# A change to a kernel

A Trainium2 kernel in raw Bass. Each change is traced through the code before it is run; then its result is given, and at the end why.

## The kernel

This version passes the check below.

~~~python
from contextlib import ExitStack
import concourse.bass as bass
from concourse import mybir
from concourse.alu_op_type import AluOpType as ALU
P = 128
F32 = mybir.dt.float32
BF16 = mybir.dt.bfloat16
I32 = mybir.dt.int32
U32 = mybir.dt.uint32
ACT = mybir.ActivationFunctionType
AX_X = mybir.AxisListType.X
LN_EPS = 1e-5
def adaln_moe_kernel(nc, x, ids, w1rw, w2b2, lang_vecs, shared_w, expert_w, out):
    S, B, H = x.shape
    A1, L, _ = w2b2.shape
    A = A1 - 1
    E = expert_w.shape[1]
    K2 = 2
    FF = K2 * P
    T = B * S
    assert S == P and H == P and shared_w.shape[1] == 2 * FF + K2 * H
    GROUPS = 2
    GB = B // GROUPS
    OVER = (T - P) // P
    TILES = E + OVER
    RARE = 4
    FIRST, KEPT, USED = 0, E, 2 * E
    AGAIN = 2 * E + 1
    ALL = AGAIN + E
    COUNT = ALL + 1
    ROW = H + 1
    NO_TOKEN = 4 * T
    slots_x = nc.dram_tensor("slots_x", (TILES * P, ROW), F32, kind="Internal").ap()
    out_rows = out.rearrange("b s h -> (b s) h")
    with ExitStack() as ctx:
        def sb(name, shape, dt=F32):
            return ctx.enter_context(nc.sbuf_tensor(name, shape, dt))
        def sem(name):
            return ctx.enter_context(nc.semaphore(name))
        bank = [ctx.enter_context(nc.psum_tensor(f"bank{i}", [P, 512], F32)) for i in range(8)]
        ident = sb("ident", [P, P])
        tri = sb("tri", [P, P], BF16)
        ones = sb("ones", [P, P], BF16)
        rev = sb("rev", [P, E])
        home = sb("home", [P, E])
        from_first = sb("from_first", [E, ALL], BF16)
        from_all = sb("from_all", [E, E + 1], BF16)
        behind = sb("behind", [1, E], BF16)
        thresholds = sb("thresholds", [E, OVER])
        bounds = sb("bounds", [1, OVER, E - 1])
        steps = sb("steps", [1, OVER])
        warm = sb("warm", [P, P], BF16)
        eps = sb("eps", [P, 1])
        lang_no = sb("lang_no", [P, 1])
        empty_row = sb("empty_row", [P, ROW])
        x_tok = sb("x_tok", [P, B, H])
        ids_sb = sb("ids_sb", [L, B], I32)
        w1_rw = sb("w1_rw", [P, L * A + E])
        w1_all = w1_rw[:, 0:L * A].rearrange("p (l a) -> p l a", l=L)
        rw = w1_rw[:, L * A:L * A + E]
        w2_all = sb("w2_all", [A + 1, L, H])
        vec_rows = sb("vec_rows", [L, A + 2 * H])
        sh_w = sb("sh_w", [P, 2 * FF + K2 * H])
        ex_w = sb("ex_w", [P, E, 2 * FF + K2 * H])
        lang_hot = sb("lang_hot", [L, B])
        params = sb("params", [P, 3 * B])
        w1_sel = sb("w1_sel", [P, B, A])
        xT = sb("xT", [P, B, S])
        hT = sb("hT", [A + 1, B, S])
        stats = sb("stats", [P, B, 6])
        mv = sb("mv", [P, B, 2])
        std = sb("std", [P, B])
        rstd = sb("rstd", [P, B])
        z_bias = sb("z_bias", [P, B])
        z = sb("z", [P, B, H])
        nT = sb("nT", [P, B, S])
        top = sb("top", [P, B])
        half_tanh = sb("half_tanh", [P, B])
        score = sb("score", [P, B])
        is_top = sb("is_top", [P, B, E])
        ranked = sb("ranked", [P, B, E])
        first = sb("first", [P, B])
        hot = sb("hot", [P, B, E], BF16)
        over_k = sb("over_k", [E, OVER])
        over_n = sb("over_n", [E, GROUPS], BF16)
        home_hot = sb("home_hot", [P, B, E])
        near = sb("near", [P, B, E])
        at_home = sb("at_home", [P, B, E])
        at_near = sb("at_near", [P, GB, E])
        beyond = sb("beyond", [P, GB, E])
        far = sb("far", [P, GB, E])
        at_last = sb("at_last", [P, B, E])
        place_hot = sb("place_hot", [P, B, E])
        table = sb("table", [P, AGAIN])
        slot = sb("slot", [P, B], U32)
        starts = sb("starts", [1, E])
        starts_kept = sb("starts_kept", [1, E])
        past = sb("past", [1, OVER, 2, E - 1])
        past_sum = sb("past_sum", [1, OVER])
        own = sb("own", [1, OVER])
        over_ex_f = sb("over_ex_f", [1, OVER])
        over_size = sb("over_size", [1, 1], I32)
        over_ex = sb("over_ex", [1, OVER], I32)
        x_rows = sb("x_rows", [P, B, ROW])
        sg = sb("sg", [P, 2, 512])
        hs = sb("hs", [P, K2, T])
        r_rows = sb("r_rows", [P, B, H])
        slot_x = sb("slot_x", [P, TILES, ROW])
        exT = sb("exT", [P, 2, P])
        eg = sb("eg", [P, 2, FF])
        eh = sb("eh", [P, 3, FF])
        ehT = sb("ehT", [P, 2, K2, P])
        y = sb("y", [P, TILES, H])
        x_in = [sem(f"x_in{i}") for i in range(GROUPS)]
        ids_in, vec_in, w1_in, w2_in = sem("ids_in"), sem("vec_in"), sem("w1_in"), sem("w2_in")
        sh_in, ex_in = sem("sh_in"), sem("ex_in")
        pool_const, dve_const, warm_set = sem("pool_const"), sem("dve_const"), sem("warm_set")
        lang_hot_done, params_ps, params_done = sem("lang_hot_done"), sem("params_ps"), sem("params_done")
        w1_even, w1_odd = sem("w1_even"), sem("w1_odd")
        xT_ps, xT_act, xT_dve = sem("xT_ps"), sem("xT_act"), sem("xT_dve")
        hT_ps, hT_act, hT_dve, v_ps = sem("hT_ps"), sem("hT_act"), sem("hT_dve"), sem("v_ps")
        stats_done, mv_done, std_done = sem("stats_done"), sem("mv_done"), sem("std_done")
        rstd_done, z_bias_done = sem("rstd_done"), sem("z_bias_done")
        z_act, z_dve, zT_ps, nT_act, nT_dve = sem("z_act"), sem("z_dve"), sem("zT_ps"), sem("nT_act"), sem("nT_dve")
        logits_ps, top_done, tanh_done, score_done = sem("logits_ps"), sem("top_done"), sem("tanh_done"), sem("score_done")
        is_top_done, ranked_done, first_done, hot_done = sem("is_top_done"), sem("ranked_done"), sem("first_done"), sem("hot_done")
        score_pool = sem("score_pool")
        count_ps, over_n_done, pos_ps, shift_ps = sem("count_ps"), sem("over_n_done"), sem("pos_ps"), sem("shift_ps")
        home_hot_done, place_hot_done, at_home_done = sem("home_hot_done"), sem("place_hot_done"), sem("at_home_done")
        table_done, near_done, at_near_done = sem("table_done"), sem("near_done"), sem("at_near_done")
        beyond_done, far_done, at_last_done, slot_done = sem("beyond_done"), sem("far_done"), sem("at_last_done"), sem("slot_done")
        starts_step, over_ex_done = sem("starts_step"), sem("over_ex_done")
        n_ps, scaled = sem("n_ps"), sem("scaled")
        fill_x, x_out, r_out = sem("fill_x"), sem("x_out"), sem("r_out")
        sg_ps, su_ps, sg_done, hs_done = sem("sg_ps"), sem("su_ps"), sem("sg_done"), sem("hs_done")
        sd_ps, r_done = sem("sd_ps"), sem("r_done")
        PIECES = [(E, E + 1), (E + 1, E + RARE), (0, 3), (3, E), (E + RARE, TILES)]
        slot_x_in = [sem(f"slot_x_in{i}") for i in range(len(PIECES))]
        class Run:
            def __init__(self, name, tiles):
                self.tiles = tiles
                self.n = len(tiles)
                self.over = sum(t >= E for t in tiles)
                self.exT_ps, self.exT_done = sem(f"{name}_exT_ps"), sem(f"{name}_exT_done")
                self.gu_ps, self.eg_done, self.eh_done = sem(f"{name}_gu_ps"), sem(f"{name}_eg_done"), sem(f"{name}_eh_done")
                self.ehT_ps, self.ehT_done = sem(f"{name}_ehT_ps"), sem(f"{name}_ehT_done")
                self.y_ps, self.y_done, self.y_out = sem(f"{name}_y_ps"), sem(f"{name}_y_done"), sem(f"{name}_y_out")
        rare = Run("rare", list(range(E + RARE, TILES)))
        main = Run("main", list(range(E, E + RARE)) + list(range(E)))
        def rare_in_use(engine):
            engine.wait_ge(over_ex_done, 2)
            return engine.value_load(over_size[0:1, 0:1], min_val=0, max_val=P * OVER) > P * RARE
        def piece_of(j):
            return next(i for i, (a, b) in enumerate(PIECES) if a <= j < b)
        WARM, VEC = 4, 5
        N_ROWS, NUM, TABLE = 6, 2, 3
        X_T = (0, 1, 0, 0)
        SH_BANKS = [(0, 1), (7, 5)]
        SH_Y = (4, 6, 2, 7)
        EX_X, EX_GU, EX_H, EX_Y = (2, 5), (0, 1), (4, 7), (3, 6)
        def pair(g, odd):
            return slice(g * GB + odd, (g + 1) * GB, 2)
        PAIRS = (0, 2, 1, 3, 4, 6, 5, 7)
        def pair_no(b):
            return 2 * (b // GB) + b % 2 + 1
        def h_place(b):
            at = (b % GB) // 2
            return bank[6 + b % 2][0:A, at * S:(at + 1) * S]
        def v_place(b):
            at = (b % GB) // 2
            return bank[(2, 3, 4, 5)[2 * (b // GB) + b % 2]][:, at * H:(at + 1) * H]
        def z_place(b):
            return bank[(0, 1, 6, 7, 7, 5, 4, 2)[b]][:, 0:S]
        numbers_ps = bank[NUM][:, 0:GB * E]
        def sh_y_place(b):
            return bank[SH_Y[b % len(SH_Y)]][:, 0:H]
        HT_ACT = (0, 2, 4, 6, 5, 7)
        HT_DVE = (1, 3)
        NT_DVE = (0, 4, 6)
        NT_ACT = (1, 2, 3, 5, 7)
        def relu_done(b):
            return (hT_dve, HT_DVE.index(b) + 1) if b in HT_DVE else (hT_act, HT_ACT.index(b) + 1)
        Z_ORDER = (0, 1, 2, 3, 4, 6, 5, 7)
        def zT_ready(b):
            return zT_ps, Z_ORDER.index(b) + 1
        def z_done(b):
            return (z_act if b % 2 else z_dve, b // 2 + 1)
        def nT_done(b):
            return (nT_dve, NT_DVE.index(b) + 1) if b in NT_DVE else (nT_act, NT_ACT.index(b) + 1)
        def load_numbers(engine, row, n, high):
            values = []
            for i in range(0, n, 4):
                regs = [engine.alloc_register(f"{row.name}_{k}") for k in range(i, min(i + 4, n))]
                engine.reg_load(regs, row[0:1, i:i + len(regs)])
                values += [engine.snap(r, min_val=0, max_val=high) for r in regs]
            return values
        block = ctx.enter_context(nc.Block())
        @block.sync
        def _(sp):
            sp.dma_start(x_tok[:, 0:GB, :], x[:, 0:GB, :]).then_inc(x_in[0], 16)
            sp.dma_start(vec_rows[:], lang_vecs).then_inc(vec_in, 16)
            sp.dma_start(w2_all[:], w2b2).then_inc(w2_in, 16)
            sp.dma_start(sh_w[:], shared_w).then_inc(sh_in, 16)
            sp.wait_ge(dve_const, 3)
            sp.dma_start(slots_x.rearrange("(j p) w -> p j w", p=P),
                         empty_row[:].unsqueeze(1).to_broadcast([P, TILES, ROW])).then_inc(fill_x, 16)
            sp.dma_start(ex_w[:, 0:E // 2, :], expert_w[:, 0:E // 2, :]).then_inc(ex_in, 16)
            sp.dma_start(ex_w[:, E // 2:E, :], expert_w[:, E // 2:E, :]).then_inc(ex_in, 16)
            sp.wait_ge(x_out, 16 * B)
            for i, (a, b) in enumerate(PIECES):
                sp.dma_start(slot_x[:, a:b, :], slots_x[a * P:b * P, :].rearrange("(j p) w -> p j w", p=P)
                             ).then_inc(slot_x_in[i], 16)
            for g in range(GROUPS):
                sp.wait_ge(r_done, (g + 1) * GB)
                sp.dma_start(out[g * GB:(g + 1) * GB].rearrange("b s h -> s b h"), r_rows[:, g * GB:(g + 1) * GB, :]
                             ).then_inc(r_out, 16)
            sp.wait_ge(slot_x_in[-1], 16)
            with sp.If(rare_in_use(sp)):
                sp.wait_ge(rare.y_out, 16 * rare.n)
            sp.wait_ge(main.y_out, 16 * main.n)
        @block.gpsimd
        def _(pool):
            nc.gpsimd.memset(ident[:], 0.0).then_inc(pool_const, 1)
            pool.wait_ge(pool_const, 1)
            nc.gpsimd.affine_select(out=ident[:], in_=ident[:], compare_op=ALU.not_equal, fill=1.0, base=0,
                                    pattern=[[-1, P]], channel_multiplier=1).then_inc(pool_const, 1)
            nc.gpsimd.iota(lang_no[:], [[0, 1]], base=0, channel_multiplier=1,
                           allow_small_or_imprecise_dtypes=True).then_inc(pool_const, 1)
            pool.wait_ge(ids_in, 16)
            lang = load_numbers(nc.gpsimd, ids_sb, B, L - 1)
            pool.wait_ge(w1_in, 16)
            for b in range(0, B, 2):
                nc.gpsimd.tensor_copy(w1_sel[:, b:b + 1, :], w1_all[:, bass.ds(lang[b], 1), :]).then_inc(w1_even, 1)
            nc.gpsimd.memset(tri[:], 1.0).then_inc(pool_const, 1)
            nc.gpsimd.memset(from_first[:, FIRST:E], float(P)).then_inc(pool_const, 1)
            nc.gpsimd.memset(from_first[:, KEPT:KEPT + E], 0.0).then_inc(pool_const, 1)
            nc.gpsimd.memset(from_first[:, USED:USED + 1], float(P)).then_inc(pool_const, 1)
            nc.gpsimd.memset(from_first[:, AGAIN:ALL], -float(P)).then_inc(pool_const, 1)
            nc.gpsimd.memset(from_all[:], float(P)).then_inc(pool_const, 1)
            pool.wait_ge(pool_const, 9)
            nc.gpsimd.affine_select(out=tri[:], in_=tri[:], compare_op=ALU.is_gt, fill=0.0, base=0,
                                    pattern=[[1, P]], channel_multiplier=-1).then_inc(pool_const, 1)
            nc.gpsimd.affine_select(out=from_first[:, FIRST:E], in_=from_first[:, FIRST:E], compare_op=ALU.is_gt,
                                    fill=0.0, base=0, pattern=[[1, E]], channel_multiplier=-1).then_inc(pool_const, 1)
            nc.gpsimd.affine_select(out=from_first[:, KEPT:KEPT + E], in_=from_first[:, KEPT:KEPT + E],
                                    compare_op=ALU.not_equal, fill=float(P), base=0, pattern=[[1, E]],
                                    channel_multiplier=-1).then_inc(pool_const, 1)
            nc.gpsimd.affine_select(out=from_first[:, AGAIN:ALL], in_=from_first[:, AGAIN:ALL], compare_op=ALU.is_gt,
                                    fill=float(P), base=0, pattern=[[1, E]], channel_multiplier=-1).then_inc(pool_const, 1)
            pool.wait_ge(pool_const, 13)
            nc.gpsimd.affine_select(out=from_first[:, AGAIN:ALL], in_=from_first[:, AGAIN:ALL],
                                    compare_op=ALU.not_equal, fill=0.0, base=0, pattern=[[1, E]],
                                    channel_multiplier=-1).then_inc(pool_const, 1)
            nc.gpsimd.affine_select(out=from_all[:], in_=from_all[:], compare_op=ALU.is_gt, fill=0.0, base=0,
                                    pattern=[[1, E + 1]], channel_multiplier=-1).then_inc(pool_const, 1)
            nc.gpsimd.iota(rev[:], [[-1, E]], base=E, channel_multiplier=0,
                           allow_small_or_imprecise_dtypes=True).then_inc(pool_const, 1)
            nc.gpsimd.iota(home[:], [[P, E]], base=0, channel_multiplier=0,
                           allow_small_or_imprecise_dtypes=True).then_inc(pool_const, 1)
            nc.gpsimd.iota(behind[:], [[-P, E]], base=P * (E - 1), channel_multiplier=0,
                           allow_small_or_imprecise_dtypes=True).then_inc(pool_const, 1)
            nc.gpsimd.iota(thresholds[:], [[P, OVER]], base=P, channel_multiplier=0,
                           allow_small_or_imprecise_dtypes=True).then_inc(pool_const, 1)
            nc.gpsimd.iota(bounds[:], [[P, OVER], [-P, E - 1]], base=P * (E - 2), channel_multiplier=0,
                           allow_small_or_imprecise_dtypes=True).then_inc(pool_const, 1)
            nc.gpsimd.iota(steps[:], [[P, OVER]], base=0, channel_multiplier=0,
                           allow_small_or_imprecise_dtypes=True).then_inc(pool_const, 1)
            nc.gpsimd.iota(x_rows[:, :, H].bitcast(I32), [[P, B]], base=0, channel_multiplier=1).then_inc(pool_const, 1)
            pool.wait_ge(tanh_done, 1)
            nc.gpsimd.tensor_scalar(score[:, 0:GB], half_tanh[:, 0:GB], 0.5, 0.5, ALU.mult, ALU.add
                                    ).then_inc(score_pool, 1)
            pool.wait_ge(pool_const, 22)
            pool.wait_ge(fill_x, 16)
            for b in range(B):
                pool.wait_ge(slot_done, b // GB + 1)
                pool.wait_ge(scaled, b + 1)
                nc.gpsimd.indirect_dma_start(
                    out=slots_x, out_offset=bass.IndirectOffsetOnAxis(ap=slot[:, b:b + 1], axis=0),
                    in_=x_rows[:, b, :], in_offset=None).then_inc(x_out, 16)
            def tiles_out(run):
                pool.wait_ge(r_out, 16 * GROUPS)
                for i, tile in enumerate(run.tiles):
                    pool.wait_ge(slot_x_in[piece_of(tile)], 16)
                    pool.wait_ge(run.y_done, i + 1)
                    nc.gpsimd.indirect_dma_start(
                        out=out_rows,
                        out_offset=bass.IndirectOffsetOnAxis(ap=slot_x[:, tile, H:H + 1].bitcast(U32), axis=0),
                        in_=y[:, tile, :], in_offset=None, bounds_check=T - 1, oob_is_err=False,
                        compute_op=ALU.add).then_inc(run.y_out, 16)
            with nc.gpsimd.If(rare_in_use(nc.gpsimd)):
                tiles_out(rare)
            tiles_out(main)
        @block.tensor
        def _(pe):
            def keep_warm(bk, n, blocks=4):
                for _ in range(n):
                    nc.tensor.matmul(bank[bk][:, 0:blocks * P], warm[:], warm[:].unsqueeze(1).to_broadcast([P, blocks, P]),
                                     start=True, stop=True)
            def turn_tokens(g):
                pe.wait_ge(x_in[g], 16)
                for b in range(g * GB, (g + 1) * GB):
                    half = 2 * g + (b % GB) // 2
                    at = b % 2 if g == 0 else b % GB
                    last = nc.tensor.transpose(bank[X_T[half]][:, at * S:(at + 1) * S], x_tok[:, b, :], ident[:])
                    if b % 2:
                        last.then_inc(xT_ps, 1)
            def start_v(g):
                for odd in range(2):
                    nc.tensor.matmul(bank[2 + 2 * g + odd][:, 0:2 * H], ident[:], x_tok[:, pair(g, odd), :],
                                     start=True, stop=False, skip_group_check=True)
            def adapter_down(g):
                for b in PAIRS[g * GB:(g + 1) * GB]:
                    if g:
                        pe.wait_ge(xT_act, 2)
                    else:
                        pe.wait_ge(xT_act if b < 2 else xT_dve, 1)
                    pe.wait_ge(w1_odd if b % 2 else w1_even, b // 2 + 1)
                    last = nc.tensor.matmul(h_place(b), w1_sel[:, b, :], xT[:, b, :], start=True, stop=True)
                    if b % GB >= 2:
                        last.then_inc(hT_ps, 1)
            def adapter_up(b):
                pe.wait_ge(*relu_done(b))
                last = nc.tensor.matmul(v_place(b), hT[:, b, :], w2_all[:, bass.ds(lang[b], 1), :], start=False,
                                        stop=(b % GB >= 2), skip_group_check=True)
                if b % GB >= 2:
                    last.then_inc(v_ps, 1)
            def turn_z(b):
                pe.wait_ge(*z_done(b))
                if b == 5:
                    pe.wait_ge(*z_done(7))
                if b == 7:
                    pe.wait_ge(place_hot_done, 1)
                nc.tensor.transpose(z_place(b), z[:, b, :], ident[:]).then_inc(zT_ps, 1)
            pe.wait_ge(warm_set, 1)
            keep_warm(WARM, 4)
            pe.wait_ge(ids_in, 16)
            lang = load_numbers(nc.tensor, ids_sb, B, L - 1)
            keep_warm(WARM, 3)
            pe.wait_ge(pool_const, 2)
            turn_tokens(0)
            start_v(0)
            pe.wait_ge(vec_in, 16)
            pe.wait_ge(lang_hot_done, 1)
            nc.tensor.matmul(bank[VEC][0:A, 0:B], vec_rows[:, 0:A], lang_hot[:], start=True, stop=True)
            nc.tensor.matmul(bank[VEC][:, B:2 * B], vec_rows[:, A:A + H], lang_hot[:], start=True, stop=True)
            nc.tensor.matmul(bank[VEC][:, 2 * B:3 * B], vec_rows[:, A + H:A + 2 * H], lang_hot[:], start=True, stop=True
                             ).then_inc(params_ps, 1)
            adapter_down(0)
            turn_tokens(1)
            pe.wait_ge(w2_in, 16)
            pe.wait_ge(dve_const, 1)
            for b in PAIRS[0:GB]:
                adapter_up(b)
            adapter_down(1)
            pe.wait_ge(params_done, 2)
            start_v(1)
            for b in PAIRS[GB:B]:
                adapter_up(b)
            keep_warm(1, 2)
            for b in range(GB):
                turn_z(b)
            def router(g):
                for b in range(g * GB, (g + 1) * GB):
                    pe.wait_ge(*nT_done(b))
                for b in range(g * GB, (g + 1) * GB):
                    last = nc.tensor.matmul(numbers_ps[:, (b % GB) * E:(b % GB + 1) * E], nT[:, b, :], rw,
                                            start=True, stop=True)
                last.then_inc(logits_ps, 1)
            def shared_up(i, u, first=0, end=GB):
                g, k = i // K2, i % K2
                if i >= 2:
                    pe.wait_ge(hs_done, i - 1)
                last = nc.tensor.matmul(bank[SH_BANKS[k][u]][:, first * S:end * S],
                                        sh_w[:, u * FF + k * P:u * FF + (k + 1) * P],
                                        nT[:, g * GB + first:g * GB + end, :], start=True, stop=True)
                if end == GB:
                    last.then_inc(su_ps if u else sg_ps, 1)
            def shared_down(b):
                pe.wait_ge(hs_done, K2 * (b // GB + 1))
                if b == 2:
                    pe.wait_ge(place_hot_done, 2)
                if b == 3:
                    pe.wait_ge(sg_done, 2 * K2)
                if b >= len(SH_Y):
                    pe.wait_ge(r_done, b - len(SH_Y) + 1)
                for k in range(K2):
                    last = nc.tensor.matmul(sh_y_place(b), hs[:, k, b * S:(b + 1) * S],
                                            sh_w[:, 2 * FF + k * H:2 * FF + (k + 1) * H],
                                            start=(k == 0), stop=(k == K2 - 1))
                last.then_inc(sd_ps, 1)
            def turn_n(g):
                if g:
                    pe.wait_ge(scaled, GB)
                for b in range(g * GB, (g + 1) * GB):
                    last = nc.tensor.transpose(bank[N_ROWS][:, (b % GB) * H:(b % GB + 1) * H], nT[:, b, :], ident[:])
                last.then_inc(n_ps, 1)
            def count(g):
                pe.wait_ge(hot_done, g + 1)
                for b in range(g * GB, (g + 1) * GB):
                    last = nc.tensor.matmul(bank[TABLE][0:E, COUNT:COUNT + 1], hot[:, b, :], ones[:, 0:1],
                                            start=False, stop=False, skip_group_check=True)
                last.then_inc(count_ps, 1)
            def places(g):
                at = numbers_ps
                nc.tensor.matmul(at, tri[:], hot[:, g * GB:(g + 1) * GB, :], start=True, stop=False,
                                 skip_group_check=True)
                for b in range((g + 1) * GB - 1):
                    after = max(b + 1, g * GB) - g * GB
                    last = nc.tensor.matmul(at[:, after * E:GB * E], ones[:],
                                            hot[:, b:b + 1, :].to_broadcast([P, GB - after, E]),
                                            start=False, stop=(b == (g + 1) * GB - 2), skip_group_check=True)
                last.then_inc(pos_ps, 1)
            keep_warm(TABLE, 2)
            router(0)
            turn_n(0)
            pe.wait_ge(sh_in, 16)
            shared_up(0, 0, 0, 2)
            pe.wait_ge(pool_const, 22)
            pe.wait_ge(dve_const, 4)
            nc.tensor.matmul(bank[TABLE][:, FIRST:FIRST + E], ones[0:1, :], behind[:], start=True, stop=False,
                             skip_group_check=True)
            count(0)
            places(0)
            pe.wait_ge(over_n_done, 1)
            nc.tensor.matmul(bank[TABLE][:, 0:ALL], over_n[:, 0:1].to_broadcast([E, P]), from_first[:], start=False, stop=False,
                             skip_group_check=True).then_inc(shift_ps, 1)
            shared_up(0, 0, 2, 4)
            shared_up(0, 1)
            for b in Z_ORDER[GB:B]:
                turn_z(b)
            router(1)
            turn_n(1)
            shared_up(1, 0)
            pe.wait_ge(table_done, 1)
            count(1)
            places(1)
            shared_up(1, 1, 0, 2)
            pe.wait_ge(over_n_done, 2)
            nc.tensor.matmul(bank[TABLE][:, AGAIN:ALL + 1], over_n[:, 1:2].to_broadcast([E, P]), from_all[:], start=False,
                             stop=True, skip_group_check=True).then_inc(shift_ps, 1)
            shared_up(1, 1, 2, 4)
            for i in range(K2, 2 * K2):
                shared_up(i, 0)
                shared_up(i, 1)
            pe.wait_ge(scaled, B)
            for b in range(B):
                shared_down(b)
            rare_used = rare_in_use(nc.tensor)
            expert = load_numbers(nc.tensor, over_ex, OVER, E - 1)
            def expert_tiles(run, expert):
                def turn_x(i):
                    pe.wait_ge(slot_x_in[piece_of(run.tiles[i])], 16)
                    if i >= 2:
                        pe.wait_ge(run.exT_done, i - 1)
                    nc.tensor.transpose(bank[EX_X[i % 2]][:, 0:P], slot_x[:, run.tiles[i], 0:H], ident[:]
                                        ).then_inc(run.exT_ps, 1)
                def gate_up(i):
                    pe.wait_ge(run.exT_done, i + 1)
                    if i >= 2:
                        pe.wait_ge(run.eh_done, i - 1)
                    if i < run.over:
                        last = nc.tensor.matmul(bank[EX_GU[i % 2]][:], exT[:, i % 2, :],
                                                ex_w[:, bass.ds(expert[i], 1), 0:2 * FF], start=True, stop=True)
                    else:
                        for k in range(2 * K2):
                            last = nc.tensor.matmul(bank[EX_GU[i % 2]][:, k * P:(k + 1) * P],
                                                    ex_w[:, expert[i], k * P:(k + 1) * P], exT[:, i % 2, :],
                                                    start=True, stop=True)
                    last.then_inc(run.gu_ps, 1)
                def turn_h(i):
                    pe.wait_ge(run.eh_done, i + 1)
                    if i >= 2:
                        pe.wait_ge(run.ehT_done, i - 1)
                    for k in range(K2):
                        last = nc.tensor.transpose(bank[EX_H[i % 2]][:, k * P:(k + 1) * P],
                                                   eh[:, i % 3, k * P:(k + 1) * P], ident[:])
                    last.then_inc(run.ehT_ps, 1)
                def down(i):
                    if i < run.over:
                        pe.wait_ge(run.ehT_done, i + 1)
                    else:
                        pe.wait_ge(run.eh_done, i + 1)
                    if i >= 2:
                        pe.wait_ge(run.y_done, i - 1)
                    for k in range(K2):
                        hidden = ehT[:, i % 2, k, :] if i < run.over else eh[:, i % 3, k * P:(k + 1) * P]
                        last = nc.tensor.matmul(bank[EX_Y[i % 2]][:, 0:H], hidden,
                                                ex_w[:, bass.ds(expert[i], 1), 2 * FF + k * H:2 * FF + (k + 1) * H],
                                                start=(k == 0), stop=(k == K2 - 1))
                    last.then_inc(run.y_ps, 1)
                turn_x(0)
                for i in range(run.n + 2):
                    if i + 1 < run.n:
                        turn_x(i + 1)
                    if i - 2 >= run.over:
                        down(i - 2)
                    if i < run.n:
                        gate_up(i)
                    if 0 <= i - 2 < run.over:
                        down(i - 2)
                    if 1 <= i <= run.over:
                        turn_h(i - 1)
            pe.wait_ge(r_done, B)
            pe.wait_ge(ex_in, 32)
            with nc.tensor.If(rare_used):
                expert_tiles(rare, expert[RARE:])
                pe.wait_ge(rare.y_done, rare.n)
            expert_tiles(main, expert[:RARE] + list(range(E)))
        @block.scalar
        def _(act):
            act.dma_start(ids_sb[:], ids.rearrange("(a b) -> a b", a=1).to_broadcast([L, B])).then_inc(ids_in, 16)
            act.dma_start(w1_rw[:], w1rw).then_inc(w1_in, 16)
            act.dma_start(x_tok[:, GB:B, :], x[:, GB:B, :]).then_inc(x_in[1], 16)
            act.wait_ge(warm_set, 2)
            nc.scalar.activation(std[:, 0:1], eps[:], ACT.Sqrt)
            def relu(b):
                act.wait_ge(hT_ps, pair_no(b))
                nc.scalar.activation(hT[0:A, b, :], h_place(b), ACT.Relu, bias=params[0:A, b:b + 1]
                                     ).then_inc(hT_act, 1)
            def deviation(g):
                act.wait_ge(mv_done, (g + 1) * GB)
                nc.scalar.activation(std[:, g * GB:(g + 1) * GB], mv[:, g * GB:(g + 1) * GB, 1], ACT.Sqrt, bias=eps[:]
                                     ).then_inc(std_done, 1)
            def normalize(b):
                act.wait_ge(z_bias_done, b // GB + 1)
                nc.scalar.activation(z[:, b, :], v_place(b), ACT.Identity, scale=rstd[:, b:b + 1],
                                     bias=z_bias[:, b:b + 1]).then_inc(z_act, 1)
            def affine(b):
                act.wait_ge(*zT_ready(b))
                nc.scalar.activation(nT[:, b, :], z_place(b), ACT.Identity, scale=params[:, B + b:B + b + 1],
                                     bias=params[:, 2 * B + b:2 * B + b + 1]).then_inc(nT_act, 1)
            def half_tanhs(g):
                act.wait_ge(top_done, g + 1)
                nc.scalar.activation(half_tanh[:, g * GB:(g + 1) * GB], top[:, g * GB:(g + 1) * GB], ACT.Tanh, scale=0.5
                                     ).then_inc(tanh_done, 1)
            def gate_silu(i):
                act.wait_ge(sg_ps, i + 1)
                if i >= 2:
                    act.wait_ge(hs_done, i - 1)
                nc.scalar.activation(sg[:, i % 2, :], bank[SH_BANKS[i % K2][0]][:], ACT.Silu).then_inc(sg_done, 1)
            def scale_rows(b):
                act.wait_ge(n_ps, b // GB + 1)
                act.wait_ge(score_done if b // GB else score_pool, 1)
                nc.scalar.activation(x_rows[:, b, 0:H], bank[N_ROWS][:, (b % GB) * H:(b % GB + 1) * H],
                                     ACT.Copy, scale=score[:, b:b + 1]).then_inc(scaled, 1)
            act.wait_ge(xT_ps, 1)
            nc.scalar.activation(xT[:, 0:2, :], bank[X_T[0]][:, 0:2 * S], ACT.Copy).then_inc(xT_act, 1)
            act.wait_ge(params_done, 1)
            relu(0)
            relu(2)
            act.wait_ge(xT_ps, 4)
            nc.scalar.activation(xT[:, GB:B, :], bank[X_T[2]][:], ACT.Copy).then_inc(xT_act, 1)
            for b in PAIRS[GB:B]:
                relu(b)
            deviation(0)
            normalize(1)
            normalize(3)
            act.wait_ge(params_done, 2)
            affine(1)
            affine(2)
            affine(3)
            deviation(1)
            act.wait_ge(std_done, GROUPS)
            nc.scalar.activation(half_tanh[:, B - 1:B], eps[:], ACT.Silu)
            half_tanhs(0)
            normalize(5)
            normalize(7)
            scale_rows(0)
            affine(5)
            affine(7)
            for b in range(1, GB):
                scale_rows(b)
            gate_silu(0)
            half_tanhs(1)
            for b in range(GB, B):
                scale_rows(b)
            for i in range(1, 2 * K2):
                gate_silu(i)
            def expert_tiles(run):
                def x_evacuate(i):
                    act.wait_ge(run.exT_ps, i + 1)
                    if i >= 2:
                        act.wait_ge(run.gu_ps, i - 1)
                    nc.scalar.activation(exT[:, i % 2, :], bank[EX_X[i % 2]][:, 0:P], ACT.Copy).then_inc(run.exT_done, 1)
                def h_evacuate(i):
                    act.wait_ge(run.ehT_ps, i + 1)
                    if i >= 2:
                        act.wait_ge(run.y_ps, i - 1)
                    nc.scalar.activation(ehT[:, i % 2, :, :], bank[EX_H[i % 2]][:, 0:FF], ACT.Copy).then_inc(run.ehT_done, 1)
                x_evacuate(0)
                for i in range(run.n + 1):
                    if i + 1 < run.n:
                        x_evacuate(i + 1)
                    if i < run.n:
                        act.wait_ge(run.gu_ps, i + 1)
                        if i >= 2:
                            act.wait_ge(run.eh_done, i - 1)
                        nc.scalar.activation(eg[:, i % 2, :], bank[EX_GU[i % 2]][:, 0:FF], ACT.Silu
                                             ).then_inc(run.eg_done, 1)
                    if 1 <= i <= run.over:
                        h_evacuate(i - 1)
            with nc.scalar.If(rare_in_use(nc.scalar)):
                expert_tiles(rare)
                act.wait_ge(rare.eh_done, rare.n)
            expert_tiles(main)
        @block.vector
        def _(dve):
            nc.vector.memset(warm[:], 0.0).then_inc(warm_set, 1)
            nc.vector.memset(eps[:], LN_EPS).then_inc(warm_set, 1)
            nc.vector.memset(hT[A:A + 1, :, :], 1.0).then_inc(dve_const, 1)
            nc.vector.memset(empty_row[:], 0.0).then_inc(dve_const, 1)
            dve.wait_ge(dve_const, 2)
            nc.vector.memset(empty_row[:, H:ROW].bitcast(I32), NO_TOKEN).then_inc(dve_const, 1)
            nc.vector.memset(ones[:], 1.0).then_inc(dve_const, 1)
            dve.wait_ge(ids_in, 16)
            dve.wait_ge(pool_const, 3)
            nc.vector.tensor_scalar(lang_hot[:], ids_sb[:], lang_no[0:L, :], None, ALU.is_equal).then_inc(lang_hot_done, 1)
            lang = load_numbers(nc.vector, ids_sb, B, L - 1)
            dve.wait_ge(w1_in, 16)
            def select_w1(b):
                nc.vector.tensor_copy(w1_sel[:, b:b + 1, :], w1_all[:, bass.ds(lang[b], 1), :]).then_inc(w1_odd, 1)
            def relu(b):
                dve.wait_ge(hT_ps, pair_no(b))
                nc.vector.tensor_scalar(hT[0:A, b, :], h_place(b), params[0:A, b:b + 1], 0.0,
                                        ALU.add, ALU.max).then_inc(hT_dve, 1)
            def statistics(b):
                dve.wait_ge(v_ps, pair_no(b))
                nc.vector.bn_stats(stats[:, b, :], v_place(b)).then_inc(stats_done, 1)
            def mean_var(b):
                dve.wait_ge(stats_done, PAIRS.index(b) + 1)
                nc.vector.bn_aggr(mv[:, b, :], stats[:, b, :]).then_inc(mv_done, 1)
            def deviation(g):
                dve.wait_ge(std_done, g + 1)
                nc.vector.reciprocal(rstd[:, g * GB:(g + 1) * GB], std[:, g * GB:(g + 1) * GB]).then_inc(rstd_done, 1)
            def bias_of_z(g):
                dve.wait_ge(rstd_done, g + 1)
                nc.vector.scalar_tensor_tensor(out=z_bias[:, g * GB:(g + 1) * GB], in0=mv[:, g * GB:(g + 1) * GB, 0],
                                               scalar=-1.0, in1=rstd[:, g * GB:(g + 1) * GB],
                                               op0=ALU.mult, op1=ALU.mult).then_inc(z_bias_done, 1)
            def normalize(b):
                dve.wait_ge(rstd_done, b // GB + 1)
                nc.vector.tensor_scalar(z[:, b, :], v_place(b), mv[:, b, 0:1], rstd[:, b:b + 1],
                                        ALU.subtract, ALU.mult).then_inc(z_dve, 1)
            def affine(b):
                dve.wait_ge(*zT_ready(b))
                dve.wait_ge(params_done, 2)
                nc.vector.tensor_scalar(nT[:, b, :], z_place(b), params[:, B + b:B + b + 1],
                                        params[:, 2 * B + b:2 * B + b + 1], ALU.mult, ALU.add).then_inc(nT_dve, 1)
            select_w1(1)
            select_w1(3)
            dve.wait_ge(xT_ps, 2)
            nc.vector.tensor_copy(xT[:, 2:GB, :], bank[X_T[1]][:, 0:2 * S]).then_inc(xT_dve, 1)
            dve.wait_ge(params_ps, 1)
            nc.vector.tensor_copy(params[0:A, 0:B], bank[VEC][0:A, 0:B]).then_inc(params_done, 1)
            select_w1(5)
            select_w1(7)
            dve.wait_ge(params_done, 1)
            relu(1)
            relu(3)
            nc.vector.tensor_copy(params[:, B:3 * B], bank[VEC][:, B:3 * B]).then_inc(params_done, 1)
            for b in PAIRS[0:GB]:
                statistics(b)
            for b in PAIRS[0:GB]:
                mean_var(b)
            deviation(0)
            normalize(0)
            bias_of_z(0)
            normalize(2)
            affine(0)
            for b in PAIRS[GB:B]:
                statistics(b)
            for b in PAIRS[GB:B]:
                mean_var(b)
            def shared_hidden(i):
                g, k = i // K2, i % K2
                dve.wait_ge(sg_done, i + 1)
                dve.wait_ge(su_ps, i + 1)
                nc.vector.tensor_tensor(hs[:, k, g * GB * S:(g + 1) * GB * S], sg[:, i % 2, :], bank[SH_BANKS[k][1]][:],
                                        ALU.mult).then_inc(hs_done, 1)
            def residual(b):
                dve.wait_ge(sd_ps, b + 1)
                nc.vector.tensor_tensor(r_rows[:, b, :], sh_y_place(b), x_tok[:, b, :], ALU.add).then_inc(r_done, 1)
            def of(g, t):
                return t[:, g * GB:(g + 1) * GB]
            def numbers(g):
                return numbers_ps.rearrange("p (b e) -> p b e", b=GB)
            def every_batch(row):
                return row.unsqueeze(1).to_broadcast([P, GB, E])
            def find_top(g):
                dve.wait_ge(logits_ps, g + 1)
                nc.vector.tensor_reduce(of(g, top), numbers(g), AX_X, ALU.max).then_inc(top_done, 1)
            def find_is_top(g):
                dve.wait_ge(top_done, g + 1)
                nc.vector.tensor_tensor(of(g, is_top), numbers(g), of(g, top).unsqueeze(2).to_broadcast([P, GB, E]),
                                        ALU.is_equal).then_inc(is_top_done, 1)
            def find_ranked(g):
                dve.wait_ge(is_top_done, g + 1)
                nc.vector.tensor_tensor(of(g, ranked), of(g, is_top), every_batch(rev[:]), ALU.mult).then_inc(ranked_done, 1)
            def find_first(g):
                dve.wait_ge(ranked_done, g + 1)
                nc.vector.tensor_reduce(of(g, first), of(g, ranked), AX_X, ALU.max).then_inc(first_done, 1)
            def find_hot(g):
                dve.wait_ge(first_done, g + 1)
                nc.vector.tensor_tensor(of(g, hot), of(g, ranked), of(g, first).unsqueeze(2).to_broadcast([P, GB, E]),
                                        ALU.is_equal).then_inc(hot_done, 1)
            def find_over_n(g):
                dve.wait_ge(count_ps, g + 1)
                if g:
                    dve.wait_ge(over_n_done, g)
                nc.vector.tensor_scalar(over_k[:], thresholds[:], bank[TABLE][0:E, COUNT:COUNT + 1], None, ALU.is_lt,
                                        ALU.add, accum_out=over_n[:, g:g + 1]).then_inc(over_n_done, 1)
            def find_home_hot(g):
                dve.wait_ge(hot_done, g + 1)
                nc.vector.tensor_tensor(of(g, home_hot), of(g, hot), every_batch(home[:]), ALU.mult).then_inc(home_hot_done, 1)
            def find_place_hot(g):
                dve.wait_ge(pos_ps, g + 1)
                nc.vector.tensor_tensor(of(g, place_hot), numbers(g), of(g, hot), ALU.mult).then_inc(place_hot_done, 1)
            def find_at_home(g):
                dve.wait_ge(home_hot_done, g + 1)
                dve.wait_ge(place_hot_done, g + 1)
                nc.vector.tensor_tensor(of(g, at_home), of(g, place_hot), of(g, home_hot), ALU.add).then_inc(at_home_done, 1)
            def find_slot(g):
                dve.wait_ge(at_last_done, g + 1)
                with nc.allow_low_precision(reason="whole numbers below 2**11"):
                    nc.vector.tensor_reduce(of(g, slot), of(g, at_last), AX_X, ALU.add).then_inc(slot_done, 1)
            dve.wait_ge(pool_const, 22)
            find_top(0)
            find_is_top(0)
            find_ranked(0)
            find_first(0)
            find_hot(0)
            deviation(1)
            find_home_hot(0)
            find_over_n(0)
            find_place_hot(0)
            bias_of_z(1)
            find_at_home(0)
            dve.wait_ge(shift_ps, 1)
            nc.vector.scalar_tensor_tensor(out=of(0, near), in0=of(0, place_hot), scalar=float(P),
                                           in1=every_batch(bank[TABLE][:, FIRST:FIRST + E]),
                                           op0=ALU.is_ge, op1=ALU.mult).then_inc(near_done, 1)
            dve.wait_ge(near_done, 1)
            dve.wait_ge(at_home_done, 1)
            nc.vector.tensor_tensor(of(0, at_last), of(0, near), of(0, at_home), ALU.add).then_inc(at_last_done, 1)
            find_slot(0)
            nc.vector.tensor_copy(table[:], bank[TABLE][:, 0:AGAIN]).then_inc(table_done, 1)
            normalize(4)
            normalize(6)
            affine(4)
            affine(6)
            shared_hidden(0)
            find_top(1)
            find_is_top(1)
            find_ranked(1)
            find_first(1)
            find_hot(1)
            find_home_hot(1)
            find_over_n(1)
            find_place_hot(1)
            dve.wait_ge(tanh_done, 2)
            nc.vector.tensor_scalar(of(1, score), of(1, half_tanh), 0.5, 0.5, ALU.mult, ALU.add).then_inc(score_done, 1)
            dve.wait_ge(place_hot_done, 2)
            dve.wait_ge(table_done, 1)
            nc.vector.tensor_tensor(beyond[:], of(1, place_hot), every_batch(table[:, KEPT:KEPT + E]), ALU.subtract
                                    ).then_inc(beyond_done, 1)
            nc.vector.scalar_tensor_tensor(out=of(1, near), in0=of(1, place_hot), scalar=float(P),
                                           in1=every_batch(table[:, FIRST:FIRST + E]),
                                           op0=ALU.is_ge, op1=ALU.mult).then_inc(near_done, 1)
            find_at_home(1)
            dve.wait_ge(beyond_done, 1)
            dve.wait_ge(shift_ps, 2)
            nc.vector.scalar_tensor_tensor(out=far[:], in0=beyond[:], scalar=float(P),
                                           in1=every_batch(bank[TABLE][:, AGAIN:AGAIN + E]),
                                           op0=ALU.is_ge, op1=ALU.mult).then_inc(far_done, 1)
            dve.wait_ge(near_done, 2)
            dve.wait_ge(at_home_done, 2)
            nc.vector.tensor_tensor(at_near[:], of(1, near), of(1, at_home), ALU.add).then_inc(at_near_done, 1)
            dve.wait_ge(far_done, 1)
            dve.wait_ge(at_near_done, 1)
            nc.vector.tensor_tensor(of(1, at_last), far[:], at_near[:], ALU.add).then_inc(at_last_done, 1)
            find_slot(1)
            shared_hidden(1)
            nc.vector.tensor_tensor(starts_kept[:], table[0:1, FIRST:E], table[0:1, KEPT:KEPT + E], ALU.add
                                    ).then_inc(starts_step, 1)
            nc.vector.tensor_tensor(past[:, :, 0, :], table[0:1, 1:E].unsqueeze(1).to_broadcast([1, OVER, E - 1]),
                                    bounds[:], ALU.is_le).then_inc(starts_step, 1)
            nc.vector.tensor_scalar(own[:], steps[:], table[0:1, USED:USED + 1], float(E - 1), ALU.is_ge, ALU.mult
                                    ).then_inc(starts_step, 1)
            dve.wait_ge(starts_step, 3)
            nc.vector.tensor_tensor(starts[:], starts_kept[:], bank[TABLE][0:1, AGAIN:ALL], ALU.add).then_inc(starts_step, 1)
            dve.wait_ge(starts_step, 4)
            nc.vector.tensor_tensor(past[:, :, 1, :], starts[:, 1:E].unsqueeze(1).to_broadcast([1, OVER, E - 1]),
                                    bounds[:], ALU.is_le).then_inc(starts_step, 1)
            dve.wait_ge(starts_step, 5)
            nc.vector.tensor_reduce(past_sum[:], past[:].rearrange("p j k e -> p j (k e)"), AX_X, ALU.add
                                    ).then_inc(starts_step, 1)
            dve.wait_ge(starts_step, 6)
            nc.vector.tensor_tensor(over_ex_f[:], past_sum[:], own[:], ALU.subtract).then_inc(starts_step, 1)
            nc.vector.tensor_copy(over_size[:], bank[TABLE][0:1, ALL:ALL + 1]).then_inc(over_ex_done, 1)
            dve.wait_ge(starts_step, 7)
            nc.vector.tensor_copy(over_ex[:], over_ex_f[:]).then_inc(over_ex_done, 1)
            shared_hidden(2)
            shared_hidden(3)
            for b in range(B):
                residual(b)
            def expert_tiles(run):
                def gated(i):
                    dve.wait_ge(run.eg_done, i + 1)
                    if i >= 3:
                        dve.wait_ge(run.ehT_ps if i - 3 < run.over else run.y_ps, i - 2)
                    nc.vector.tensor_tensor(eh[:, i % 3, :], eg[:, i % 2, :], bank[EX_GU[i % 2]][:, FF:2 * FF],
                                            ALU.mult).then_inc(run.eh_done, 1)
                def y_copy(i):
                    dve.wait_ge(run.y_ps, i + 1)
                    nc.vector.tensor_copy(y[:, run.tiles[i], :], bank[EX_Y[i % 2]][:, 0:H]).then_inc(run.y_done, 1)
                for i in range(run.n + 2):
                    if i >= 2:
                        y_copy(i - 2)
                    if i < run.n:
                        gated(i)
            with nc.vector.If(rare_in_use(nc.vector)):
                expert_tiles(rare)
            expert_tiles(main)
def kernel(**inputs):
    import numpy as _np
    import concourse.bacc as _bacc
    from concourse import mybir as _mybir
    from concourse.bass_utils import run_bass_kernel_spmd as _run
    a = {name: _np.asarray(value) for name, value in inputs.items()}
    L, H, A = a["L0_cond_W1"].shape
    E, _, FF = a["L0_ffn_expert_gate"].shape
    down = a["L0_ffn_expert_down"].reshape(E, FF // H, H, H).transpose(2, 0, 1, 3).reshape(H, E, FF // H * H)
    packed = {
        "x": a["x"].transpose(1, 0, 2),
        "ids": a["itok_B_0_8"],
        "w1rw": _np.concatenate([a["L0_cond_W1"].transpose(1, 0, 2).reshape(H, L * A), a["L0_ffn_router_w"].T], axis=1),
        "w2b2": _np.concatenate([a["L0_cond_W2"].transpose(1, 0, 2), a["L0_cond_b2"][None]], axis=0),
        "lang_vecs": _np.concatenate([a["L0_cond_b1"], a["L0_cond_gamma"], a["L0_cond_beta"]], axis=1),
        "shared_w": _np.concatenate([a["L0_ffn_shared_gate"], a["L0_ffn_shared_up"],
                                     a["L0_ffn_shared_down"].reshape(FF // H, H, H).transpose(1, 0, 2).reshape(H, FF)],
                                    axis=1),
        "expert_w": _np.concatenate([a["L0_ffn_expert_gate"].transpose(1, 0, 2),
                                     a["L0_ffn_expert_up"].transpose(1, 0, 2), down], axis=2),
    }
    nc = _bacc.Bacc("TRN2", target_bir_lowering=False, num_devices=1)
    arrays, args = {}, []
    for name, value in packed.items():
        value = _np.ascontiguousarray(value)
        arrays[f"in_{name}_dram"] = value
        args.append(nc.dram_tensor(f"in_{name}_dram", value.shape, _mybir.dt.from_np(value.dtype), kind="ExternalInput").ap())
    out = nc.dram_tensor("out_dram", a["x"].shape, _mybir.dt.float32, kind="ExternalOutput").ap()
    adaln_moe_kernel(nc, *args, out)
    r = _run(nc, [arrays], core_ids=[0])
    return r.results[0]["out_dram"]
~~~

## The check

Each version is built for the chip and then run in the instruction-level simulator with its race detector on. The run must end, and the outputs must be finite and agree with the reference within bounds. A version can fail by a data race, a semaphore race, a deadlock, NaN or inf, wrong values, a read of memory that it has not written, or a refusal by the build. The simulator fills memory that was never written with NaN and refuses most reads of bytes that still belong to an earlier tile. The race detector takes semaphore waits and drains, with what follows from them, as order. Queue order serves between TensorE's matmuls and transposes, except in the row-tile case below; on another engine it does not order a compute instruction's write after an earlier compute instruction's read, whatever the distance. It also counts as data races, when nothing orders them, two engines on one PSUM bank and 32-partition quadrant, reads included; two matmuls from different row tiles of one tiling mode into one bank and quadrant; and two Pool instructions in which different Q7 cores both read or both write the same 16 partitions, the cores being counted from each operand's start partition. A wait on an engine's compute instruction covers its earlier compute instructions. Most reads of SBUF or PSUM bytes last written under another tensor's name are refused, padding included.

## Change 1, to the kernel above

~~~diff
--- before.py
+++ after.py
@@ -134,7 +134,7 @@
         fill_x, x_out, r_out = sem("fill_x"), sem("x_out"), sem("r_out")
         sg_ps, su_ps, sg_done, hs_done = sem("sg_ps"), sem("su_ps"), sem("sg_done"), sem("hs_done")
         sd_ps, r_done = sem("sd_ps"), sem("r_done")
-        PIECES = [(E, E + 1), (E + 1, E + RARE), (0, 3), (3, E), (E + RARE, TILES)]
+        PIECES = [*((E + i, E + i + 1) for i in range(RARE)), *((i, i + 2) for i in range(0, E, 2)), (E + RARE, TILES)]
         slot_x_in = [sem(f"slot_x_in{i}") for i in range(len(PIECES))]
         class Run:
             def __init__(self, name, tiles):
@@ -198,12 +198,14 @@
         @block.sync
         def _(sp):
             sp.dma_start(x_tok[:, 0:GB, :], x[:, 0:GB, :]).then_inc(x_in[0], 16)
-            sp.dma_start(vec_rows[:], lang_vecs).then_inc(vec_in, 16)
+            sp.dma_start(x_tok[:, GB:B, :], x[:, GB:B, :]).then_inc(x_in[1], 16)
             sp.dma_start(w2_all[:], w2b2).then_inc(w2_in, 16)
+            sp.wait_ge(x_in[1], 16)
             sp.dma_start(sh_w[:], shared_w).then_inc(sh_in, 16)
             sp.wait_ge(dve_const, 3)
             sp.dma_start(slots_x.rearrange("(j p) w -> p j w", p=P),
                          empty_row[:].unsqueeze(1).to_broadcast([P, TILES, ROW])).then_inc(fill_x, 16)
+            sp.wait_ge(sh_in, 16)
             sp.dma_start(ex_w[:, 0:E // 2, :], expert_w[:, 0:E // 2, :]).then_inc(ex_in, 16)
             sp.dma_start(ex_w[:, E // 2:E, :], expert_w[:, E // 2:E, :]).then_inc(ex_in, 16)
             sp.wait_ge(x_out, 16 * B)
@@ -332,13 +334,12 @@
                     pe.wait_ge(place_hot_done, 1)
                 nc.tensor.transpose(z_place(b), z[:, b, :], ident[:]).then_inc(zT_ps, 1)
             pe.wait_ge(warm_set, 1)
-            keep_warm(WARM, 4)
-            pe.wait_ge(ids_in, 16)
-            lang = load_numbers(nc.tensor, ids_sb, B, L - 1)
-            keep_warm(WARM, 3)
+            keep_warm(WARM, 7)
             pe.wait_ge(pool_const, 2)
             turn_tokens(0)
             start_v(0)
+            pe.wait_ge(ids_in, 16)
+            lang = load_numbers(nc.tensor, ids_sb, B, L - 1)
             pe.wait_ge(vec_in, 16)
             pe.wait_ge(lang_hot_done, 1)
             nc.tensor.matmul(bank[VEC][0:A, 0:B], vec_rows[:, 0:A], lang_hot[:], start=True, stop=True)
@@ -362,7 +363,6 @@
             def router(g):
                 for b in range(g * GB, (g + 1) * GB):
                     pe.wait_ge(*nT_done(b))
-                for b in range(g * GB, (g + 1) * GB):
                     last = nc.tensor.matmul(numbers_ps[:, (b % GB) * E:(b % GB + 1) * E], nT[:, b, :], rw,
                                             start=True, stop=True)
                 last.then_inc(logits_ps, 1)
@@ -510,7 +510,7 @@
         def _(act):
             act.dma_start(ids_sb[:], ids.rearrange("(a b) -> a b", a=1).to_broadcast([L, B])).then_inc(ids_in, 16)
             act.dma_start(w1_rw[:], w1rw).then_inc(w1_in, 16)
-            act.dma_start(x_tok[:, GB:B, :], x[:, GB:B, :]).then_inc(x_in[1], 16)
+            act.dma_start(vec_rows[:], lang_vecs).then_inc(vec_in, 16)
             act.wait_ge(warm_set, 2)
             nc.scalar.activation(std[:, 0:1], eps[:], ACT.Sqrt)
             def relu(b):
@@ -563,13 +563,12 @@
             act.wait_ge(std_done, GROUPS)
             nc.scalar.activation(half_tanh[:, B - 1:B], eps[:], ACT.Silu)
             half_tanhs(0)
+            for b in range(GB):
+                scale_rows(b)
             normalize(5)
             normalize(7)
-            scale_rows(0)
             affine(5)
             affine(7)
-            for b in range(1, GB):
-                scale_rows(b)
             gate_silu(0)
             half_tanhs(1)
             for b in range(GB, B):
@@ -748,7 +747,6 @@
             normalize(6)
             affine(4)
             affine(6)
-            shared_hidden(0)
             find_top(1)
             find_is_top(1)
             find_ranked(1)
@@ -779,6 +777,7 @@
             dve.wait_ge(at_near_done, 1)
             nc.vector.tensor_tensor(of(1, at_last), far[:], at_near[:], ALU.add).then_inc(at_last_done, 1)
             find_slot(1)
+            shared_hidden(0)
             shared_hidden(1)
             nc.vector.tensor_tensor(starts_kept[:], table[0:1, FIRST:E], table[0:1, KEPT:KEPT + E], ALU.add
                                     ).then_inc(starts_step, 1)
~~~

### Trace

1. The diff in its order.
- `PIECES`: four single overflow tiles, pairs of home tiles, then the rare range. Touches `slot_x_in`, `slot_x` and `piece_of`.
- SP queue: `vec_rows` leaves; `x_tok[:, GB:B]` arrives with `x_in[1]`. New waits are `x_in[1] >= 16` before `sh_w` and `sh_in >= 16` before `ex_w`.
- PE start: seven `keep_warm(WARM, ...)` blocks on bank 4 in one run; the `ids_in` wait and `load_numbers` go after `start_v(0)`.
- `router(g)`: the two loops become one, so each `nT_done(b)` wait sits just before its own matmul into `numbers_ps` (bank 2).
- ACT queue: `vec_rows` replaces the second `x_tok` half.
- ACT: `scale_rows(1..3)` goes ahead of `normalize(5)`, `normalize(7)`, `affine(5)` and `affine(7)`; it reads bank 6 and writes `x_rows`, incrementing `scaled`.
- DVE: `shared_hidden(0)` goes from before `find_top(1)` to after `find_slot(1)`; it reads bank 1 and `sg`, incrementing `hs_done`.

2. `PIECES`. `x` has B batches; `PAIRS` names 0..7, so B=8, GB=4, T=1024, OVER=7. The overflow tiles are E..E+6. Singles cover E..E+3 and the last piece covers E+4..E+6. The pairs from `range(0, E, 2)` cover 0..E-1 if E is even; E is not printed as a number. With E=8 there are 4+4+1=9 pieces, four more semaphores than before. Does any reader use an old index? `piece_of(run.tiles[i])` finds the piece by range on PE and Pool, and `slot_x_in[-1]` is still the rare range. Each piece has its own semaphore, raised once to 16. The Trainium skill (Trainium Architecture) gives 256 semaphores on the core, of which some are reserved. The named ones here number roughly one hundred. Closed for even E.

3. SP and ACT loads. Is a new wait circular? `sp.wait_ge(x_in[1], 16)` follows the DMA that raises it, two lines earlier on SP, and `sp.wait_ge(sh_in, 16)` follows `sh_w`. Neither DMA waits on anything later. `x_in[1]` has one incrementer still, because the ACT line is gone. `vec_in` likewise has one, now on ACT. The readers wait: `turn_tokens(1)` on `x_in[1]`, the VEC matmuls on `vec_in`. `start_v(1)` comes after `turn_tokens(1)` on PE. `residual` on DVE is behind `sd_ps`, from later PE work. Closed.

4. PE start. `turn_tokens(0)` needs `x_in[0]` and `ident` (`pool_const >= 2`); `start_v(0)` needs `x_tok` pairs 0 and 2, 1 and 3. Neither uses `lang`. The first use of `lang` on PE is `adapter_up`, after the moved `load_numbers`, and `ids_in >= 16` precedes the register load. Bank 4 warm matmuls are TensorE writes only, and `start_v(1)` later starts the bank again with `start=True` on the same engine. Closed.

5. `router(0)`, now interleaved. The trip for b=0 waits `nT_dve >= 1`, then writes bank 2 columns 0:E. Who else uses bank 2? `v_place(0)` and `v_place(2)` are there, read by DVE `statistics` and `normalize(0)`, `normalize(2)`. DVE runs `normalize(2)` before `affine(0)`, whose increment is `nT_dve`=1, so that wait covers both reads. `z_place(0..3)` are banks 0, 1, 6, 7, so the outstanding `affine(1..3)` on ACT do not touch bank 2. The shorter waits are enough for g=0.

6. `router(1)`, now interleaved. `z_place` is `bank[(0, 1, 6, 7, 7, 5, 4, 2)[b]][:, 0:S]`: b=4 is bank 7, b=5 bank 5, b=6 bank 4, b=7 bank 2. So `turn_z(7)`, last in `Z_ORDER[GB:B]` = 4, 6, 5, 7, writes bank 2 columns 0..127. Its reader is ACT's `affine(7)`, which increments `nT_act` to 5 (`NT_ACT` = 1, 2, 3, 5, 7).

7. Waits of `router(1)` by trip: b=4 waits `nT_dve >= 2`; b=5 `nT_act >= 4`; b=6 `nT_dve >= 3`; b=7 `nT_act >= 5`. Before the change all four stood ahead of the first matmul. Now the b=4 matmul writes `numbers_ps[:, 0:E]`, bank 2, all four quadrants, after only `nT_dve >= 2`.

8. Does something else order `affine(7)` before that matmul? `nT_dve`=2 comes from DVE `affine(4)`, which waits `zT_ps >= 5` and `params_done`; neither follows `affine(7)`. PE's earlier waits are in `turn_z(7)`: `z_act >= 4` is `normalize(7)`, which precedes `affine(5)` and `affine(7)` on ACT; `place_hot_done >= 1` is DVE work on group 0. In fact `affine(7)` waits `zT_ps >= 8`, the transpose immediately before this matmul on PE. So the matmul is issued straight behind the transpose when `affine(4)` is done, while ACT has yet to read the bank. Nothing orders the read and the write; the b=5 matmul at `nT_act >= 4` has the same fault. The bytes overlap as well (columns 0:E of `z_place(7)`), so data could be lost too. The Trainium skill (PSUM page) also makes a TensorE write with a ScalarE read in one bank and quadrant a collision.

9. DVE readers of bank 2 for group 0: `find_top(0)`, `find_is_top(0)` and `find_place_hot(0)` all finish by `place_hot_done` 1, which `turn_z(7)` waits for. That side stays ordered.

10. ACT move. Can `scale_rows(1..3)` ahead of `normalize(5)` block? It needs `n_ps >= 1` and `score_pool >= 1`, as `scale_rows(0)` already did at nearly that spot. `turn_n(0)` follows `router(0)`, which needs only group 0 `nT`; Pool's `score` needs `tanh_done >= 1`, issued by `half_tanhs(0)` just before. No cycle. `turn_n(1)` waits `scaled >= 4`, met earlier now.

11. DVE move. Who needs `hs_done >= 1`? `shared_up(2, 0)`, `shared_up(2, 1)` and `gate_silu(2)`. Before `find_slot(1)`, DVE needs `logits_ps` 2, `count_ps` 2, `pos_ps` 2, `shift_ps` 2 and `tanh_done` 2. PE reaches the last `shift_ps` ahead of `shared_up(2, 0)`, and ACT does `half_tanhs(1)` after `gate_silu(0)`, before `gate_silu(2)`. Bank 1 is rewritten first by `shared_up(2, 1)`, after `hs_done >= 1`; `sg[:, 0]` by `gate_silu(2)`, also after it. Closed, no deadlock.

12. Weighing. Loads, pieces and both moves hold, and no hang is expected before group 1. The fault to be met is in `router(1)`: the b=4 matmul into bank 2 has no order with ACT's `affine(7)` read of the same bank and columns. The missing order is independent of timing, so the race detector should report a data race, ahead of any comparison of values.

Verdict before the run: it fails with a data race (chance of passing: 3 in 100).

### Result

The version failed with a data race.

~~~text
PsumBankConflict: PSUM bank conflict (core 0): Activation READ(bank2) and the earlier PE WRITE(bank2) both use PSUM bank 2, partitions 0-31, and nothing orders them: the earlier instruction is PE instruction #72 and engine Activation is only synchronized with PE instructions through #71.
Prior Instruction I-502 :  PE Matmult wait:S[nT_dve]>=2 out=[dt.float32@bank2_set:[[512, 128], [1, 8]]] in=[dt.float32@w1_rw_set+320:[[328, 128], [1, 8]], dt.float32@nT_set+512:[[1024, 128], [1, 128]]] start_tensor_calc=True stop_tensor_calc=True tile_size=(128, 128) tile_position=(0, 0) 
Current Instruction I-979 : ACT Activation wait:S[zT_ps]>=8 out=[dt.float32@nT_set+896:[[1024, 128], [1, 128]]] in=[dt.float32@bank2_set:[[512, 128], [1, 128]], dt.float32@params_set+23:[[24, 128], [1, 1]], dt.float32@params_set+15:[[24, 128], [1, 1]], 0] func=ActivationFunctionType.Identity  update:S[nT_act]++1
~~~

## Trying a fix

Steps 7 and 8 found this: I-502, PE #72, is the b=4 matmul of `router(1)` behind only `nT_dve >= 2`, and I-979 is `affine(7)` behind `zT_ps >= 8`, reading bank 2. Ordering that write needs `nT_act >= 5` ahead of the first group-1 matmul.

~~~diff
--- before.py
+++ after.py
@@ -362,4 +362,6 @@
                 turn_z(b)
             def router(g):
+                if g:
+                    pe.wait_ge(*nT_done(B - 1))
                 for b in range(g * GB, (g + 1) * GB):
                     pe.wait_ge(*nT_done(b))
~~~

For g=1, `nT_done(7)` is `nT_act >= 5`, so `affine(7)` has read bank 2 before any group-1 matmul writes it; the interleaved trips stay. `router(0)` keeps its shorter waits, since `normalize(0)` and `normalize(2)` precede `affine(0)` on DVE. No cycle arises: `affine(7)` needs only the transpose already issued and earlier ACT work. The later `nT_act >= 4` wait is already met. The remaining risk is a fault hidden in the moved DVE or ACT work. Chance of passing: 93 in 100.

The patched version passed the check.

The run confirms that `nT_act >= 5` ahead of `router(1)` is enough for the check; it was not run on a chip. The patch cures the fault. It gives up the b=4, b=5 and b=6 matmuls ahead of `affine(7)`; in group 1 the b=4 wait (`nT_dve >= 2`) and the b=6 wait (`nT_dve >= 3`) can still hold after the new one, and the b=4 and b=5 matmuls can still go ahead of the b=6 wait. `router(0)` stays interleaved. Another place to mend is `z_place(7)`, with a bank other than that of `numbers_ps`; the other uses of that bank would need an order too.

## Why change 1 failed

The check's text gives the rule: two engines on one PSUM bank and quadrant need an order, reads included. Before the change, the separate loop waited for all four `nT_done(b)` ahead of the first matmul. That kept ACT's read of bank 2 ahead of every `router(1)` write.

On a chip the result could be wrong: the matmul can overwrite columns 0..7 before they are read, or collide with the read (not run).

The trace in hindsight. The forecast of the change was right, and steps 6 to 8 decided it. Step 2 left E open ("E is not printed as a number"); the message's eight output columns give E=8, so the pairs cover all home tiles and there are nine pieces. Step 1 names only `scale_rows(1..3)` as moved; by the diff `scale_rows(0)` also goes ahead of `normalize(5)` and `normalize(7)`, and the waits in step 10 cover it. Step 8 lists the b=5 matmul as exposed too; by the code the b=6 one, at `nT_dve >= 3`, was as well. In the patched version all of them come after `affine(7)`. That version also keeps the reordered loads, the pieces and the two moved helpers, and the check accepted them.

To carry over. When a loop of waits is merged into the loop of matmuls behind it, check for each early matmul whether a wait that now comes later was guarding its output bank against another engine's read or write.
